# Gated state-space mixer, then top-2 mixture of experts with shared experts

A Trainium2 kernel in raw Bass, and a series of changes to it. Each change is traced through the code, then its result is given.

The kernel projects 1024 tokens, convolves and gates them, and forms the state-space mixing as masked decay matrices for 16 batch and head pairs. It then normalises, scores 8 experts per token and picks two. The tensor engine fills PSUM banks; the scalar and vector engines empty them; the GpSimd engine builds segment weights and issues the indirect DMAs; the sync engine issues the plain loads and stores. Two shared experts run in four units while the vector engine computes the routing. Tokens are then scattered into 23 tiles of 128 slots, pushed through the expert weights in double-buffered tile steps, and gathered back. One block per engine holds all instructions, and explicit semaphore counts order them, including the reuse of `area`, where later buffers lie over earlier ones.

## The inputs

The reference program's inputs, by name, type and shape:

~~~text
L0_attn_u: float32 [4, 256, 256]
L0_attn_in_proj_w: float32 [1156, 256]
L0_attn_conv_w: float32 [640, 4]
L0_attn_conv_b: float32 [640]
L0_attn_A_log: float32 [4]
L0_attn_dt_bias: float32 [4]
L0_attn_D_skip: float32 [4]
L0_attn_norm_w: float32 [512]
L0_attn_o_proj_w: float32 [256, 512]
L0_ffn_w_router: float32 [8, 256]
L0_ffn_wg: float32 [8, 640, 256]
L0_ffn_wu: float32 [8, 640, 256]
L0_ffn_wd: float32 [8, 256, 640]
L0_ffn_sg: float32 [2, 640, 256]
L0_ffn_su: float32 [2, 640, 256]
L0_ffn_sd: float32 [2, 256, 640]
~~~

## The kernel

This version passes the check below.

~~~python
from contextlib import ExitStack
import numpy as np
import concourse.bass as bass
from concourse import mybir
F32 = mybir.dt.float32
I32 = mybir.dt.int32
ALU = mybir.AluOpType
ACT = mybir.ActivationFunctionType
AX = mybir.AxisListType
P = 128
NB, L, DM = 4, 256, 256
TOK = NB * L
NT = TOK // P
KD = DM // P
NH, HD, DS = 4, 128, 64
DI = NH * HD
TAPS = 4
D_PROJ = 2 * DI + 2 * DS + NH
NX = NH + 1
HALF = TOK // 2
NE, TOPK, NSH, FI = 8, 2, 2, 640
FT = FI // P
CH = [(0, 256), (256, 256), (512, 128)]
NC = len(CH)
GU = 2 * FI
EW = KD * GU + FT * DM
DOWN = KD * GU
N_TILES = (TOK * TOPK - NE) // P + NE
SLOTS = N_TILES * P
RMS_EPS, LN_EPS = 1e-6, 1e-5
MAX_EXP = 88.7
NQ = NB * NH
C_ID = 0
C_TRI = C_ID + P
C_STR = C_TRI + 3 * P
C_LOW = C_STR + 2 * P
C_THR = C_LOW + NE * NE
C_TIL = C_THR + NE * NE
C_END = C_TIL + N_TILES
S_CW = 0
S_CB = S_CW + NX * TAPS
S_AL = S_CB + NX
S_DB = S_AL + NH
S_DK = S_DB + NH
S_NW = S_DK + NH
S_WR = S_NW + NH
S_END = S_WR + KD * NE
def gate_column(it):
    for at, width in CH:
        if at <= it * P < at + width:
            return 2 * at + it * P - at, 2 * at + width + it * P - at
    raise AssertionError
def build(nc, uT_d, u_d, inw_d, small_d, consts_d, ow_d, ew_d, out_d):
    ctx = ExitStack()
    with ctx:
        def sb(name, shape, dt=F32):
            return ctx.enter_context(nc.sbuf_tensor(name, shape, dt))
        def sem(name):
            return ctx.enter_context(nc.semaphore(name))
        x_slots = nc.dram_tensor("x_slots", [SLOTS, DM], F32, kind="Internal").ap()
        y_slots = nc.dram_tensor("y_slots", [SLOTS, DM], F32, kind="Internal").ap()
        experts = sb("expert_w", [P, NE * EW])
        shared = sb("shared_w", [P, NSH * EW])
        x1 = sb("x1", [P, NT, DM])
        x1T = sb("x1T", [P, KD, TOK])
        area = sb("area", [P, 8192])
        consts = sb("consts_sb", [P, C_END])
        small = sb("small_sb", [P, S_END])
        zeros = x1T[:, 0, 0:DM]
        vec = sb("vec", [P, 1180])
        FREE_EXPERTS = 3
        at = [FREE_EXPERTS * EW]
        def carve(tensor, width, cursor):
            view = tensor[:, cursor[0]:cursor[0] + width]
            cursor[0] += width
            return view
        uT = carve(experts, KD * TOK, at).rearrange("p (k t) -> p k t", k=KD)
        inw = carve(experts, KD * D_PROJ, at).rearrange("p (k e) -> p k e", k=KD)
        xcv = carve(experts, NX * TOK, at).rearrange("p (c t) -> p c t", c=NX)
        c_low = carve(experts, TOK, at)
        sz = carve(experts, NH * TOK, at).rearrange("p (c t) -> p c t", c=NH)
        xdt = carve(experts, NT * DI, at).rearrange("p (t h d) -> p t h d", t=NT, h=NH)
        res = carve(experts, DM, at)
        assert at[0] <= NE * EW
        at = [0]
        ow = carve(area, NH * DM, at).rearrange("p (h e) -> p h e", h=NH)
        decay = [carve(area, 3 * P, at) for _ in range(2)]
        lseg = [carve(area, 3 * P, at) for _ in range(2)]
        wts = [carve(area, 3 * P, at) for _ in range(2)]
        scores = [carve(area, 3 * P, at) for _ in range(2)]
        yg = [carve(area, NH * L, at).rearrange("p (h t) -> p h t", h=NH) for _ in range(2)]
        ysq = [carve(area, NH * L, at).rearrange("p (h t) -> p h t", h=NH) for _ in range(2)]
        assert at[0] <= 8192
        at = [0]
        acc = carve(area, NT * DM, at).rearrange("p (t d) -> p t d", t=NT)
        loop_at = at[0]
        guT = [carve(area, FT * HALF, at).rearrange("p (i t) -> p i t", i=FT) for _ in range(2)]
        sgate = [carve(area, HALF, at) for _ in range(2)]
        assert at[0] <= 8192
        at = [loop_at]
        xin = [carve(area, DM, at) for _ in range(2)]
        xinT = [carve(area, DM, at).rearrange("p (k t) -> p k t", k=KD) for _ in range(2)]
        sg_t = [carve(area, w, at) for _, w in CH]
        gu_t = [carve(area, FI, at) for _ in range(2)]
        guT_t = [carve(area, FI, at).rearrange("p (i t) -> p i t", i=FT) for _ in range(2)]
        yout = [carve(area, DM, at) for _ in range(2)]
        assert at[0] <= 8192
        at = [0]
        rows = [carve(shared, NT * DM, at).rearrange("p (t d) -> p t d", t=NT) for _ in range(TOPK)]
        assert at[0] <= NSH * EW
        at = [0]
        def v(width, **dims):
            view = carve(vec, width, at)
            return view.rearrange(f"p ({' '.join(dims)}) -> p {' '.join(dims)}", **dims) if dims else view
        dt_x, dt_a, dt_e, dt_u, dt_m, dt_l = (v(NT * NH) for _ in range(6))
        dt_ = v(NT * NH, t=NT, h=NH)
        dA = v(NT * NH, t=NT, h=NH)
        neg_A = v(NH)
        half_neg = v(NT)
        ms = v(NT * NH, t=NT, h=NH)
        rinv = v(NT * NH, t=NT, h=NH)
        stats = v(2 * 6, t=2, s=6)
        mv = v(NT * 2, t=NT, s=2)
        vpe = v(NT)
        rstd = v(NT)
        e_sc = v(NT * NE)
        score = v(NT * NE, t=NT, e=NE)
        rank = v(NT * NE, t=NT, e=NE)
        sel = v(NT * NE, t=NT, e=NE)
        first = v(NT * NE, t=NT, e=NE)
        second = v(NT * NE, t=NT, e=NE)
        picked = v(NT * NE, t=NT, e=NE)
        denom = v(NT)
        wk = [v(NT) for _ in range(TOPK)]
        run = [v(NT * NE, t=NT, e=NE) for _ in range(2)]
        slot = v(NT * NE, t=NT, e=NE)
        slot_f = v(NT)
        tiles_of = v(NE)
        tile_end = v(NE)
        cmp8 = v(NE * NE, i=NE, j=NE)
        til_e = v(N_TILES)
        slot_i = sb("slot_i", [P, TOPK, NT], I32)
        tile_off = sb("tile_off", [1, N_TILES], I32)
        assert at[0] <= 1180
        by_pair = guT[1].rearrange("p i t -> p (i t)")
        beats = by_pair[:, 0:NT * NE * NE].rearrange("p (t i j) -> p t i j", t=NT, i=NE)
        ties = by_pair[:, NT * NE * NE:2 * NT * NE * NE].rearrange("p (t i j) -> p t i j", t=NT, i=NE)
        ended = sb("ended", [P, N_TILES, NE])
        bank = [ctx.enter_context(nc.psum_tensor(f"bank{i}", [P, 512], F32)) for i in range(6)]
        pair_bank = ctx.enter_context(nc.psum_tensor("pair_bank", [P, 1024], F32))
        SEG, YB, TB, MISC = bank[0:2], bank[2:4], bank[4], bank[5]
        RING = 5
        ident = consts[:, C_ID:C_ID + P]
        tri = consts[:, C_TRI:C_TRI + 3 * P]
        ones_strict = consts[:, C_STR:C_STR + 2 * P]
        ones = consts[:, C_STR:C_STR + P]
        low = consts[:, C_LOW:C_LOW + NE * NE].rearrange("p (i j) -> p i j", i=NE)
        thr = consts[:, C_THR:C_THR + NE * NE].rearrange("p (i j) -> p i j", i=NE)
        ld_uT, ld_inw, ld_small, ld_const, ld_u, ld_ow = (
            sem(n) for n in ("ld_uT", "ld_inw", "ld_small", "ld_const", "ld_u", "ld_ow"))
        ld_sh = [sem(f"ld_sh{j}") for j in range(NSH)]
        ld_exp = sem("ld_exp")
        dt_proj = sem("dt_proj")
        proj_ready = sem("proj_ready")
        z_done, tap0_done, conv_done, silu_done = (
            sem(n) for n in ("z_done", "tap0_done", "conv_done", "silu_done"))
        c_moved = [sem(f"c_moved{i}") for i in range(2)]
        dve, act_s, pool_s = sem("dve_step"), sem("act_step"), sem("pool_step")
        dt_in, dt_exp, dt_u_ready, dt_ln, a_exp, da_ready = (
            sem(n) for n in ("dt_in", "dt_exp", "dt_u_ready", "dt_ln", "a_exp", "da_ready"))
        pool_const = sem("pool_const")
        ow_scaled = sem("ow_scaled")
        l_ready, seg_ready, exp_done, w_ready, y_ready, y_read, yg_ready, ysq_ready = (
            sem(n) for n in ("l_ready", "seg_ready", "exp_done", "w_ready", "y_ready", "y_read", "yg_ready",
                             "ysq_ready"))
        tb_ready, tb_free = sem("tb_ready"), sem("tb_free")
        ss_ready, ms_ready, rinv_ready, op_ready, op_free, var_ready, rstd_ready, x1_ready = (
            sem(n) for n in ("ss_ready", "ms_ready", "rinv_ready", "op_ready", "op_free", "var_ready",
                             "rstd_ready", "x1_ready"))
        x1T_psum, x1T_ready = sem("x1T_psum"), sem("x1T_ready")
        logit_ready, logit_clamped, score_exp, sel_ready, prefix_ready, prefix_read, slots_ready, table_ready = (
            sem(n) for n in ("logit_ready", "logit_clamped", "score_exp", "sel_ready", "prefix_ready", "prefix_read",
                             "slots_ready", "table_ready"))
        h_ready, sg_ready, gu_ready, d_ready, d_free = (
            sem(n) for n in ("h_ready", "sg_ready", "gu_ready", "d_ready", "d_free"))
        zeros_ready, zeroed, scattered = sem("zeros_ready"), sem("zeroed"), sem("scattered")
        x_loaded = [sem(f"x_loaded{i}") for i in range(2)]
        y_stored = [sem(f"y_stored{i}") for i in range(2)]
        xt_psum, xt_ready, th_ready, tsg_ready, tgu_ready, gt_psum, gt_ready, ty_psum, ty_ready = (
            sem(n) for n in ("xt_psum", "xt_ready", "th_ready", "tsg_ready", "tgu_ready", "gt_psum",
                             "gt_ready", "ty_psum", "ty_ready"))
        gathered = [sem(f"gathered{t}") for t in range(NT)]
        fvar_ready, frstd_ready, final_ready, out_stored = (
            sem(n) for n in ("fvar_ready", "frstd_ready", "final_ready", "out_stored"))
        proj = [(half, kind, c) for half in range(2)
                for kind, c in [("x", c) for c in range(NX)] + [("z", c) for c in range(NH)]]
        x_before = [sum(k == "x" for _, k, _ in proj[:n + 1]) for n in range(len(proj))]
        z_before = [sum(k == "z" for _, k, _ in proj[:n + 1]) for n in range(len(proj))]
        OP_SLOT = {2 * t + 5: t for t in range(NT)}
        MS_SLOT = {2 * t + 6: t for t in range(NT)}
        RES_SLOT = {2 * t + 7: t for t in range(NT)}
        X1_SLOT = {2 * t + 8: t for t in range(NT)}
        X1T_SLOT = {2 * t + 9: t for t in range(NT)}
        NSLOT = 2 * (NT - 1) + 10
        block = ctx.enter_context(nc.Block())
        @block.sync
        def _(sp):
            sp.dma_start(inw, inw_d).then_inc(ld_inw, 16)
            sp.dma_start(uT, uT_d).then_inc(ld_uT, 16)
            sp.dma_start(small[:, :], small_d).then_inc(ld_small, 16)
            sp.dma_start(consts[:, :], consts_d).then_inc(ld_const, 16)
            sp.dma_start(x1[:, :, :], u_d.rearrange("(t p) d -> p t d", p=P)).then_inc(ld_u, 16)
            sp.dma_start(ow, ow_d).then_inc(ld_ow, 16)
            sp.wait_ge(zeros_ready, 1)
            sp.dma_start(x_slots.rearrange("(s p) d -> p s d", p=P),
                         zeros[:, None, :].to_broadcast([P, N_TILES, DM])).then_inc(zeroed, 16)
            for j in range(NSH):
                sp.dma_start(shared[:, j * EW:(j + 1) * EW], ew_d[NE + j]).then_inc(ld_sh[j], 16)
            for e in range(FREE_EXPERTS):
                sp.dma_start(experts[:, e * EW:(e + 1) * EW], ew_d[e]).then_inc(ld_exp, 16)
            for half in range(2):
                sp.wait_ge(silu_done, NX * (half + 1))
                sp.dma_start(c_low[0:DS, half * HALF:(half + 1) * HALF],
                             xcv[DS:2 * DS, NH, half * HALF:(half + 1) * HALF]).then_inc(c_moved[half], 16)
            sp.wait_ge(x1_ready, NT)
            for e in range(FREE_EXPERTS, NE):
                sp.dma_start(experts[:, e * EW:(e + 1) * EW], ew_d[e]).then_inc(ld_exp, 16)
            def load_tile(s, u):
                sp.dma_start(xin[u], x_slots[bass.ds(s * P, P), :]).then_inc(x_loaded[u], 16)
            def store_tile(s, u):
                sp.wait_ge(ty_ready, s + 1)
                sp.dma_start(y_slots[bass.ds(s * P, P), :], yout[u]).then_inc(y_stored[u], 16)
            sp.wait_ge(scattered, 16 * TOPK * NT)
            sp.wait_ge(d_ready, (2 * NSH - 1) * (NT // 2))
            load_tile(0, 0)
            load_tile(1, 1)
            with sp.Fori(0, N_TILES // 2 - 1) as i:
                for u in range(2):
                    sp.wait_ge(xt_psum, 2 * i + u + 1)
                    load_tile(2 * i + u + 2, u)
                    store_tile(2 * i + u, u)
            sp.wait_ge(xt_psum, N_TILES - 2)
            load_tile(N_TILES - 1, 0)
            for s in range(N_TILES - 3, N_TILES):
                store_tile(s, s % 2)
            for t in range(NT):
                sp.wait_ge(final_ready, t + 1)
                sp.dma_start(out_d[t * P:(t + 1) * P, :], acc[:, t, :]).then_inc(out_stored, 16)
            sp.wait_ge(out_stored, 16 * NT)
        @block.tensor
        def _(pe):
            mm = nc.tensor.matmul
            pe.wait_ge(ld_inw, 16)
            pe.wait_ge(ld_uT, 16)
            for t in range(NT):
                for k in range(KD):
                    last = mm(MISC[:, t * NH:(t + 1) * NH], uT[:, k, t * P:(t + 1) * P],
                              inw[:, k, D_PROJ - NH:D_PROJ], start=(k == 0), stop=(k == KD - 1))
            last.then_inc(dt_proj, 1)
            def ring_free(n):
                if proj[n][1] == "x":
                    pe.wait_ge(conv_done, x_before[n])
                else:
                    pe.wait_ge(z_done, z_before[n])
            for n, (half, kind, c) in enumerate(proj):
                if n >= RING:
                    ring_free(n - RING)
                column = c * P + (DI if kind == "x" else 0)
                for k in range(KD):
                    last = mm(bank[n % RING][:, :], inw[:, k, column:column + P],
                              uT[:, k, half * HALF:(half + 1) * HALF], start=(k == 0), stop=(k == KD - 1))
                last.then_inc(proj_ready, 1)
            def x_rows(b):
                half = b // 2
                pe.wait_ge(silu_done, NX * half + NH)
                for tt in range(2):
                    t = 2 * b + tt
                    if 3 * b + tt:
                        pe.wait_ge(tb_free, 3 * b + tt)
                    for h in range(NH):
                        last = nc.tensor.transpose(TB[:, h * P:(h + 1) * P], xcv[:, h, t * P:(t + 1) * P], ident)
                    last.then_inc(tb_ready, 1)
                pe.wait_ge(silu_done, NX * (half + 1))
                pe.wait_ge(c_moved[half], 16)
                pe.wait_ge(tb_free, 3 * b + 2)
                t0 = b * L
                mm(TB[:, 0:L], xcv[0:DS, NH, t0:t0 + P], c_low[0:DS, t0:t0 + L], start=True, stop=True)
                mm(TB[:, L:L + P], xcv[0:DS, NH, t0 + P:t0 + L], c_low[0:DS, t0 + P:t0 + L],
                   start=True, stop=True).then_inc(tb_ready, 1)
            def segments(q):
                pe.wait_ge(l_ready, 2 * q + 2)
                if q >= 2:
                    pe.wait_ge(exp_done, q - 1)
                s, l = SEG[q % 2], lseg[q % 2]
                mm(s[:, 0:L], l[:, 0:P], tri[:, 0:L], start=True, stop=False)
                mm(s[:, P:L], l[:, P:2 * P], tri[:, 0:P], start=False, stop=True)
                mm(s[:, L:L + P], l[:, 2 * P:3 * P], tri[:, 0:P], start=True, stop=True).then_inc(seg_ready, 1)
            def outputs(q):
                b, h = divmod(q, NH)
                pe.wait_ge(tb_free, 3 * b + 2)
                pe.wait_ge(w_ready, q + 1)
                if q >= 2:
                    pe.wait_ge(y_read, q - 1)
                y, w = YB[q % 2], wts[q % 2]
                mm(y[:, 0:L], xdt[:, 2 * b, h, :], w[:, 0:L], start=True, stop=False)
                mm(y[:, P:L], xdt[:, 2 * b + 1, h, :], w[:, L:L + P], start=False, stop=True).then_inc(y_ready, 1)
            def out_projection(t, transposed):
                b, tt = divmod(t, 2)
                pe.wait_ge(ysq_ready, NH * (b + 1))
                pe.wait_ge(yg_ready, NH * (b + 1))
                if transposed:
                    pe.wait_ge(x1T_ready, transposed)
                if t:
                    pe.wait_ge(ms_ready, t)
                else:
                    pe.wait_ge(dt_in, 1)
                for h in range(NH):
                    last = mm(MISC[:, h:h + 1], ysq[b % 2][:, h, tt * P:(tt + 1) * P], ones[:, 0:1],
                              start=True, stop=True)
                last.then_inc(ss_ready, 1)
                if t:
                    pe.wait_ge(op_free, t)
                else:
                    pe.wait_ge(ow_scaled, 1)
                for h in range(NH):
                    last = mm(pair_bank[:, h * DM:(h + 1) * DM], yg[b % 2][:, h, tt * P:(tt + 1) * P],
                              ow[:, h, :], start=True, stop=True)
                last.then_inc(op_ready, 1)
            def x1_transpose(t, sums_before):
                pe.wait_ge(x1_ready, t + 1)
                pe.wait_ge(ms_ready, sums_before)
                if t:
                    pe.wait_ge(x1T_ready, t)
                for k in range(KD):
                    last = nc.tensor.transpose(MISC[:, k * P:(k + 1) * P], x1[:, t, k * P:(k + 1) * P], ident)
                last.then_inc(x1T_psum, 1)
            pe.wait_ge(ld_const, 16)
            for n in range(len(proj) - RING, len(proj)):
                ring_free(n)
            transposed = 0
            for q in range(NSLOT):
                if q < NQ and q % NH == 0:
                    x_rows(q // NH)
                if q < NQ:
                    segments(q)
                if 1 <= q <= NQ:
                    outputs(q - 1)
                if q in X1T_SLOT:
                    x1_transpose(X1T_SLOT[q], sum(slot < q for slot in OP_SLOT))
                    transposed += 1
                if q in OP_SLOT:
                    out_projection(OP_SLOT[q], transposed)
            pe.wait_ge(x1T_ready, NT)
            for t in range(NT):
                for k in range(KD):
                    last = mm(MISC[:, t * NE:(t + 1) * NE], x1T[:, k, t * P:(t + 1) * P],
                              small[:, S_WR + k * NE:S_WR + (k + 1) * NE], start=(k == 0), stop=(k == KD - 1))
            last.then_inc(logit_ready, 1)
            def shared_down(unit):
                j, th = divmod(unit, 2)
                pe.wait_ge(gu_ready, FT * (unit + 1))
                for tt in range(NT // 2):
                    n = unit * (NT // 2) + tt
                    if n >= 2:
                        pe.wait_ge(d_free, n - 1)
                    for i in range(FT):
                        last = mm(pair_bank[:, (n % 2) * 512:(n % 2) * 512 + DM],
                                  guT[unit % 2][:, i, tt * P:(tt + 1) * P],
                                  shared[:, j * EW + DOWN + i * DM:j * EW + DOWN + (i + 1) * DM],
                                  start=(i == 0), stop=(i == FT - 1))
                    last.then_inc(d_ready, 1)
            for unit in range(2 * NSH):
                j, th = divmod(unit, 2)
                pe.wait_ge(ld_sh[j], 16)
                for i in range(FT):
                    g = unit * FT + i
                    if g >= 2:
                        pe.wait_ge(gu_ready, g - 1)
                    for w, column in enumerate(gate_column(i)):
                        for k in range(KD):
                            base = j * EW + k * GU + column
                            last = mm(bank[2 * (g % 2) + w][:, :], shared[:, base:base + P],
                                      x1T[:, k, th * HALF:(th + 1) * HALF], start=(k == 0), stop=(k == KD - 1))
                    last.then_inc(h_ready, 1)
                    if g == 5:
                        pe.wait_ge(sel_ready, 1)
                        mm(MISC[:, 0:NT * NE], tri[:, 0:P], sel.rearrange("p t e -> p (t e)"), start=True, stop=True)
                        mm(MISC[:, NT * NE:2 * NT * NE], ones, sel.rearrange("p t e -> p (t e)"),
                           start=True, stop=True).then_inc(prefix_ready, 1)
                if unit:
                    shared_down(unit - 1)
            shared_down(2 * NSH - 1)
            def tile_transpose(u, turn):
                pe.wait_ge(x_loaded[u], 16 * turn + 16)
                for k in range(KD):
                    last = nc.tensor.transpose(bank[5][:, k * P:(k + 1) * P], xin[u][:, k * P:(k + 1) * P], ident)
                last.then_inc(xt_psum, 1)
            def tile_hidden(s, u, first=False):
                off = pe.value_load(tile_off[0:1, bass.ds(s, 1)], min_val=0, max_val=(NE - 1) * EW)
                pe.wait_ge(xt_ready, s + 1)
                for c, (a, w) in enumerate(CH):
                    if not first:
                        pe.wait_ge(tgu_ready, NC * s + c - (NC - 1))
                    for k in range(KD):
                        last = mm(bank[c][:, 0:2 * w], xinT[u][:, k, :],
                                  experts[:, bass.ds(off + (k * GU + 2 * a), 2 * w)],
                                  start=(k == 0), stop=(k == KD - 1))
                    last.then_inc(th_ready, 1)
            def tile_gu_transpose(s, u, first=False):
                pe.wait_ge(tgu_ready, NC * s + NC)
                if not first:
                    pe.wait_ge(gt_ready, 2 * s)
                for i in range(FT):
                    to = bank[3][:, i * P:(i + 1) * P] if i < 4 else bank[4][:, 0:P]
                    last = nc.tensor.transpose(to, gu_t[u][:, i * P:(i + 1) * P], ident)
                last.then_inc(gt_psum, 1)
            def tile_down(s, u, first=False):
                off = pe.value_load(tile_off[0:1, bass.ds(s, 1)], min_val=0, max_val=(NE - 1) * EW)
                pe.wait_ge(gt_ready, 2 * s + 2)
                if not first:
                    pe.wait_ge(ty_ready, s)
                for i in range(FT):
                    last = mm(pair_bank[:, 0:DM], guT_t[u][:, i, :],
                              experts[:, bass.ds(off + (DOWN + i * DM), DM)], start=(i == 0), stop=(i == FT - 1))
                last.then_inc(ty_psum, 1)
            def tile_step(s, u, next_turn, first=False, second=False, last=False):
                tile_hidden(s, u, first)
                if not last:
                    tile_transpose(1 - u, next_turn)
                if not first:
                    tile_down(s - 1, 1 - u, first=second)
                tile_gu_transpose(s, u, first)
            pe.wait_ge(table_ready, 1)
            pe.wait_ge(d_free, NT * NSH)
            pe.wait_ge(ld_exp, 16 * NE)
            tile_transpose(0, 0)
            tile_step(0, 0, 0, first=True)
            tile_step(1, 1, 1, second=True)
            tile_step(2, 0, 1)
            with pe.Fori(1, N_TILES // 2 - 1) as i:
                tile_step(2 * i + 1, 1, i + 1)
                tile_step(2 * i + 2, 0, i + 1)
            tile_step(N_TILES - 2, 1, N_TILES // 2)
            tile_step(N_TILES - 1, 0, 0, last=True)
            tile_down(N_TILES - 1, 0)
        @block.scalar
        def _(act):
            do = nc.scalar.activation
            act.wait_ge(ld_small, 16)
            do(neg_A, small[:, S_AL:S_AL + NH], ACT.Exp).then_inc(a_exp, 1)
            act.wait_ge(dt_in, 1)
            do(dt_e, dt_a, ACT.Exp).then_inc(dt_exp, 1)
            act.wait_ge(dt_u_ready, 1)
            do(dt_l, dt_u, ACT.Ln).then_inc(dt_ln, 1)
            for n, (half, kind, c) in enumerate(proj):
                act.wait_ge(proj_ready, n + 1)
                ps, cols = bank[n % RING][:, :], slice(half * HALF, (half + 1) * HALF)
                if kind == "x":
                    tap = S_CW + c * TAPS + TAPS - 1
                    do(xcv[:, c, cols], ps, ACT.Identity, bias=small[:, S_CB + c:S_CB + c + 1],
                       scale=small[:, tap:tap + 1]).then_inc(tap0_done, 1)
                else:
                    do(sz[:, c, cols], ps, ACT.Sigmoid).then_inc(z_done, 1)
                if c == NH - 1 and kind == "z":
                    for m in range(NX):
                        act.wait_ge(conv_done, NX * half + m + 1)
                        do(xcv[:, m, cols], xcv[:, m, cols], ACT.Silu).then_inc(silu_done, 1)
            for q in range(NSLOT):
                if q < NQ:
                    act.wait_ge(seg_ready, q + 1)
                    if q >= 2:
                        act.wait_ge(w_ready, q - 1)
                    do(decay[q % 2], SEG[q % 2][:, 0:3 * P], ACT.Exp).then_inc(exp_done, 1)
                if 2 <= q < NQ + 2:
                    b, h = divmod(q - 2, NH)
                    act.wait_ge(yg_ready, q - 1)
                    if b >= 2:
                        act.wait_ge(ss_ready, 2 * (b - 1))
                    do(ysq[b % 2][:, h, :], yg[b % 2][:, h, :], ACT.Square).then_inc(ysq_ready, 1)
                if q in X1T_SLOT:
                    t = X1T_SLOT[q]
                    if t == 0:
                        act.wait_ge(zeroed, 16)
                    act.wait_ge(x1T_psum, t + 1)
                    do(x1T[:, :, t * P:(t + 1) * P], MISC[:, 0:DM].rearrange("p (k t) -> p k t", k=KD),
                       ACT.Copy).then_inc(x1T_ready, 1)
            act.wait_ge(logit_clamped, 1)
            do(e_sc, e_sc, ACT.Exp).then_inc(score_exp, 1)
            for g in range(2 * NSH * FT):
                act.wait_ge(h_ready, g + 1)
                if g >= 2:
                    act.wait_ge(gu_ready, g - 1)
                do(sgate[g % 2], bank[2 * (g % 2)][:, :], ACT.Silu).then_inc(sg_ready, 1)
            def tile_silu(s):
                for c, (a, w) in enumerate(CH):
                    act.wait_ge(th_ready, NC * s + c + 1)
                    do(sg_t[c], bank[c][:, 0:w], ACT.Silu).then_inc(tsg_ready, 1)
            def tile_columns(s, u):
                act.wait_ge(xt_psum, s + 1)
                do(xinT[u], bank[5][:, 0:DM].rearrange("p (k t) -> p k t", k=KD), ACT.Copy).then_inc(xt_ready, 1)
            def tile_result(s, u, turn):
                act.wait_ge(ty_psum, s + 1)
                if turn is not None:
                    act.wait_ge(y_stored[u], 16 * turn)
                do(yout[u], pair_bank[:, 0:DM], ACT.Copy).then_inc(ty_ready, 1)
            tile_columns(0, 0)
            tile_silu(0)
            tile_columns(1, 1)
            tile_silu(1)
            tile_columns(2, 0)
            tile_result(0, 0, None)
            tile_silu(2)
            tile_columns(3, 1)
            tile_result(1, 1, None)
            with act.Fori(1, N_TILES // 2 - 1) as i:
                tile_silu(2 * i + 1)
                tile_columns(2 * i + 2, 0)
                tile_result(2 * i, 0, i)
                tile_silu(2 * i + 2)
                tile_columns(2 * i + 3, 1)
                tile_result(2 * i + 1, 1, i)
            tile_silu(N_TILES - 2)
            tile_columns(N_TILES - 1, 0)
            tile_result(N_TILES - 3, 0, N_TILES // 2 - 1)
            tile_silu(N_TILES - 1)
            tile_result(N_TILES - 2, 1, N_TILES // 2 - 1)
            tile_result(N_TILES - 1, 0, N_TILES // 2)
        @block.gpsimd
        def _(pool):
            g = nc.gpsimd
            g.memset(zeros, 0.0).then_inc(zeros_ready, 1)
            g.memset(half_neg, -0.5).then_inc(pool_s, 1)
            def weights_of_sum(q):
                b, h = divmod(q, NH)
                if q >= 2:
                    pool.wait_ge(seg_ready, q - 1)
                l = lseg[q % 2]
                g.tensor_scalar(l[:, 0:P], ones_strict[:, P:2 * P], dA[:, 2 * b, h:h + 1], None,
                                ALU.mult).then_inc(l_ready, 1)
                g.tensor_scalar(l[:, P:3 * P], ones_strict, dA[:, 2 * b + 1, h:h + 1], None,
                                ALU.mult).then_inc(l_ready, 1)
            pool.wait_ge(ld_const, 16)
            pool.wait_ge(da_ready, 1)
            pool.wait_ge(pool_s, 1)
            weights_of_sum(0)
            for q in range(NSLOT):
                if q + 1 < NQ:
                    weights_of_sum(q + 1)
                if q in MS_SLOT:
                    t = MS_SLOT[q]
                    pool.wait_ge(ms_ready, t + 1)
                    g.tensor_tensor(rinv[:, t, :], ms[:, t, :], half_neg[:, 0:NH], ALU.pow).then_inc(rinv_ready, 1)
                if q in RES_SLOT:
                    t = RES_SLOT[q]
                    pool.wait_ge(var_ready, t + 1)
                    g.tensor_tensor(rstd[:, t:t + 1], vpe[:, t:t + 1], half_neg[:, 0:1],
                                    ALU.pow).then_inc(rstd_ready, 1)
            pool.wait_ge(slots_ready, TOPK)
            pool.wait_ge(x1_ready, NT)
            pool.wait_ge(zeroed, 16)
            for t in range(NT):
                for k in range(TOPK):
                    g.indirect_dma_start(x_slots, bass.IndirectOffsetOnAxis(ap=slot_i[:, k, t:t + 1], axis=0),
                                         x1[:, t, :], None).then_inc(scattered, 16)
            pool.wait_ge(y_stored[0], 16 * (N_TILES // 2 + 1))
            pool.wait_ge(y_stored[1], 16 * (N_TILES // 2))
            for t in range(NT):
                for k in range(TOPK):
                    g.indirect_dma_start(rows[k][:, t, :], None, y_slots,
                                         bass.IndirectOffsetOnAxis(ap=slot_i[:, k, t:t + 1], axis=0)
                                         ).then_inc(gathered[t], 16)
            pool.wait_ge(fvar_ready, NT)
            g.tensor_tensor(rstd, vpe, half_neg, ALU.pow).then_inc(frstd_ready, 1)
        @block.vector
        def _(vec_e):
            V = nc.vector
            steps = [0]
            def link(instruction):
                steps[0] += 1
                instruction.then_inc(dve, 1)
                vec_e.wait_ge(dve, steps[0])
            def per_head(x, shape):
                return x[:, None, :].to_broadcast(shape)
            vec_e.wait_ge(ld_small, 16)
            vec_e.wait_ge(dt_proj, 1)
            th3 = [P, NT, NH]
            link(V.tensor_tensor(dt_x.rearrange("p (t h) -> p t h", t=NT),
                                 MISC[:, 0:NT * NH].rearrange("p (t h) -> p t h", t=NT),
                                 per_head(small[:, S_DB:S_DB + NH], th3), ALU.add))
            V.scalar_tensor_tensor(dt_a, dt_x, -1.0, dt_x, ALU.mult, ALU.min).then_inc(dt_in, 1)
            vec_e.wait_ge(dt_exp, 1)
            V.tensor_scalar(dt_u, dt_e, 1.0, None, ALU.add).then_inc(dt_u_ready, 1)
            vec_e.wait_ge(dt_u_ready, 1)
            link(V.tensor_scalar(dt_a, dt_u, -1.0, None, ALU.add))
            link(V.tensor_scalar(dt_m, dt_a, 0.0, None, ALU.is_equal))
            link(V.tensor_tensor(dt_a, dt_a, dt_m, ALU.add))
            link(V.reciprocal(dt_a, dt_a))
            link(V.tensor_tensor(dt_a, dt_a, dt_e, ALU.mult))
            vec_e.wait_ge(dt_ln, 1)
            link(V.tensor_tensor(dt_l, dt_l, dt_m, ALU.add))
            link(V.tensor_tensor(dt_l, dt_l, dt_a, ALU.mult))
            link(V.scalar_tensor_tensor(dt_.rearrange("p t h -> p (t h)"), dt_x, 0.0, dt_l, ALU.max, ALU.add))
            vec_e.wait_ge(a_exp, 1)
            V.scalar_tensor_tensor(dA, dt_, -1.0, per_head(neg_A, th3), ALU.mult, ALU.mult).then_inc(da_ready, 1)
            vec_e.wait_ge(ld_ow, 16)
            V.tensor_tensor(ow, ow, small[:, S_NW:S_NW + NH, None].to_broadcast([P, NH, DM]),
                            ALU.mult).then_inc(ow_scaled, 1)
            for n, (half, kind, c) in enumerate(proj):
                if kind != "x":
                    continue
                vec_e.wait_ge(tap0_done, x_before[n])
                raw = bank[n % RING][:, :].rearrange("p (b t) -> p b t", b=2)
                y = xcv[:, c, half * HALF:(half + 1) * HALF].rearrange("p (b t) -> p b t", b=2)
                for d in range(1, TAPS):
                    tap = S_CW + c * TAPS + TAPS - 1 - d
                    step = V.scalar_tensor_tensor(y[:, :, d:], raw[:, :, 0:L - d], small[:, tap:tap + 1],
                                                  y[:, :, d:], ALU.mult, ALU.add)
                    if d < TAPS - 1:
                        link(step)
                    else:
                        step.then_inc(conv_done, 1)
            vec_e.wait_ge(ld_const, 16)
            def x_rows(b):
                for tt in range(2):
                    t = 2 * b + tt
                    vec_e.wait_ge(tb_ready, 3 * b + tt + 1)
                    V.tensor_tensor(xdt[:, t, :, :], TB[:, :].rearrange("p (h d) -> p h d", h=NH),
                                    dt_[:, t, :, None].to_broadcast([P, NH, HD]), ALU.mult).then_inc(tb_free, 1)
                vec_e.wait_ge(tb_ready, 3 * b + 3)
                V.tensor_tensor(scores[b % 2], TB[:, 0:3 * P], tri, ALU.mult).then_inc(tb_free, 1)
            def weights(q):
                if q % NH == 0:
                    vec_e.wait_ge(tb_free, 3 * (q // NH) + 3)
                vec_e.wait_ge(exp_done, q + 1)
                if q >= 2:
                    vec_e.wait_ge(y_ready, q - 1)
                V.tensor_tensor(wts[q % 2], decay[q % 2], scores[(q // NH) % 2], ALU.mult).then_inc(w_ready, 1)
            def gated(q):
                b, h = divmod(q, NH)
                cols = slice(b * L, (b + 1) * L)
                vec_e.wait_ge(y_ready, q + 1)
                if b >= 2:
                    vec_e.wait_ge(op_ready, 2 * (b - 1))
                y = yg[b % 2][:, h, :]
                V.scalar_tensor_tensor(y, xcv[:, h, cols], small[:, S_DK + h:S_DK + h + 1], YB[q % 2][:, 0:L],
                                       ALU.mult, ALU.add).then_inc(y_read, 1)
                vec_e.wait_ge(y_read, q + 1)
                V.tensor_tensor(y, y, sz[:, h, cols], ALU.mult).then_inc(yg_ready, 1)
            def mean_square(t):
                vec_e.wait_ge(ss_ready, t + 1)
                V.tensor_scalar(ms[:, t, :], MISC[:, 0:NH], 1.0 / HD, RMS_EPS, ALU.mult,
                                ALU.add).then_inc(ms_ready, 1)
            def moments(row, t):
                link(V.bn_stats(stats[:, 0, :], row))
                link(V.bn_aggr(mv[:, t, :], stats[:, 0, :]))
                return V.tensor_scalar(vpe[:, t:t + 1], mv[:, t, 1:2], LN_EPS, None, ALU.add)
            def normalise(out, row, t):
                return V.tensor_scalar(out, row, mv[:, t, 0:1], rstd[:, t:t + 1], ALU.subtract, ALU.mult)
            def residual(t):
                if t == 0:
                    vec_e.wait_ge(ld_u, 16)
                vec_e.wait_ge(rinv_ready, t + 1)
                vec_e.wait_ge(op_ready, t + 1)
                for h in range(NH):
                    step = V.scalar_tensor_tensor(res, pair_bank[:, h * DM:(h + 1) * DM], rinv[:, t, h:h + 1],
                                                  res if h else x1[:, t, :], ALU.mult, ALU.add)
                    if h < NH - 1:
                        link(step)
                step.then_inc(op_free, 1)
                vec_e.wait_ge(op_free, t + 1)
                moments(res, t).then_inc(var_ready, 1)
            for q in range(NSLOT):
                if q < NQ and q % NH == 0:
                    x_rows(q // NH)
                if q < NQ:
                    weights(q)
                if 1 <= q <= NQ:
                    gated(q - 1)
                if q in X1_SLOT:
                    t = X1_SLOT[q]
                    vec_e.wait_ge(rstd_ready, t + 1)
                    normalise(x1[:, t, :], res, t).then_inc(x1_ready, 1)
                if q in RES_SLOT:
                    residual(RES_SLOT[q])
                if q in MS_SLOT:
                    mean_square(MS_SLOT[q])
            tij = [P, NT, NE, NE]
            of_tokens = "p t e -> p (t e)"
            vec_e.wait_ge(logit_ready, 1)
            V.tensor_scalar(e_sc, MISC[:, 0:NT * NE], -1.0, MAX_EXP, ALU.mult, ALU.min).then_inc(logit_clamped, 1)
            def compare_scores():
                vec_e.wait_ge(score_exp, 1)
                link(V.tensor_scalar(e_sc, e_sc, 1.0, None, ALU.add))
                link(V.reciprocal(score.rearrange(of_tokens), e_sc))
                V.tensor_tensor(beats, score[:, :, None, :].to_broadcast(tij), score[:, :, :, None].to_broadcast(tij),
                                ALU.is_gt)
                link(V.tensor_tensor(ties, score[:, :, None, :].to_broadcast(tij),
                                     score[:, :, :, None].to_broadcast(tij), ALU.is_equal))
            def rank_scores():
                link(V.tensor_tensor(ties, ties, low[:, None, :, :].to_broadcast(tij), ALU.mult))
                link(V.tensor_tensor(beats, beats, ties, ALU.add))
                link(V.tensor_reduce(rank, beats, AX.X, ALU.add))
                V.tensor_scalar(sel, rank, float(TOPK), None, ALU.is_lt).then_inc(sel_ready, 1)
                V.tensor_scalar(first, rank, 0.0, None, ALU.is_equal)
                link(V.tensor_scalar(second, rank, 1.0, None, ALU.is_equal))
            def weigh():
                vec_e.wait_ge(sel_ready, 1)
                link(V.tensor_tensor(picked, sel, score, ALU.mult))
                link(V.tensor_reduce(denom, picked, AX.X, ALU.add))
                link(V.reciprocal(denom, denom))
                for k, which in enumerate((first, second)):
                    link(V.tensor_tensor(picked, which, score, ALU.mult))
                    link(V.tensor_reduce(wk[k], picked, AX.X, ALU.add))
                    link(V.tensor_tensor(wk[k], wk[k], denom, ALU.mult))
            def prefix(of):
                return MISC[:, of * NT * NE:(of + 1) * NT * NE].rearrange("p (t e) -> p t e", t=NT)
            def count_tokens():
                vec_e.wait_ge(prefix_ready, 1)
                link(V.tensor_copy(run[0], prefix(1)))
                src, dst, d = 0, 1, 1
                while d < NT:
                    V.tensor_copy(run[dst][:, 0:d, :], run[src][:, 0:d, :])
                    link(V.tensor_tensor(run[dst][:, d:, :], run[src][:, d:, :], run[src][:, 0:NT - d, :], ALU.add))
                    src, dst, d = dst, src, 2 * d
                assert src == 1
                ee = [P, NE, NE]
                link(V.tensor_tensor(cmp8, run[1][:, NT - 1, :, None].to_broadcast(ee), thr, ALU.is_gt))
                link(V.tensor_reduce(tiles_of, cmp8, AX.X, ALU.add))
                link(V.tensor_tensor(cmp8, tiles_of[:, None, :].to_broadcast(ee), low, ALU.mult))
                link(V.tensor_reduce(tile_end, cmp8, AX.X, ALU.add))
            def place_tokens():
                link(V.tensor_tensor(slot, prefix(0), run[1], ALU.add))
                link(V.tensor_tensor(slot, slot, prefix(1), ALU.subtract))
                link(V.scalar_tensor_tensor(slot, tile_end[:, None, :].to_broadcast([P, NT, NE]), float(P), slot,
                                            ALU.mult, ALU.add))
                for k, which in enumerate((first, second)):
                    link(V.tensor_tensor(picked, which, slot, ALU.mult))
                    link(V.tensor_reduce(slot_f, picked, AX.X, ALU.add))
                    V.tensor_scalar(slot_i[:, k, :], slot_f, -1.0, None, ALU.add).then_inc(slots_ready, 1)
            def tile_table():
                link(V.tensor_tensor(tile_end, tile_end, tiles_of, ALU.add))
                te = [P, N_TILES, NE]
                link(V.tensor_tensor(ended[:, :, :], consts[:, C_TIL:C_TIL + N_TILES, None].to_broadcast(te),
                                     tile_end[:, None, :].to_broadcast(te), ALU.is_ge))
                link(V.tensor_reduce(til_e, ended[:, :, :], AX.X, ALU.add))
                V.tensor_scalar(tile_off[:, :], til_e[0:1, :], float(NE - 1), float(EW), ALU.min,
                                ALU.mult).then_inc(table_ready, 1)
            after = {0: compare_scores, 1: rank_scores, 2: weigh, 6: count_tokens, 7: place_tokens, 8: tile_table}
            def shared_result(unit):
                j, th = divmod(unit, 2)
                for tt in range(NT // 2):
                    n, t = unit * (NT // 2) + tt, th * (NT // 2) + tt
                    vec_e.wait_ge(d_ready, n + 1)
                    V.tensor_tensor(acc[:, t, :], pair_bank[:, (n % 2) * 512:(n % 2) * 512 + DM],
                                    acc[:, t, :] if j else x1[:, t, :], ALU.add).then_inc(d_free, 1)
            for unit in range(2 * NSH):
                for i in range(FT):
                    n = unit * FT + i
                    vec_e.wait_ge(sg_ready, n + 1)
                    if i == 0 and unit >= 2:
                        vec_e.wait_ge(d_ready, (unit - 1) * (NT // 2))
                    V.tensor_tensor(guT[unit % 2][:, i, :], sgate[n % 2], bank[2 * (n % 2) + 1][:, :],
                                    ALU.mult).then_inc(gu_ready, 1)
                    if n in after:
                        after[n]()
                if unit:
                    shared_result(unit - 1)
            shared_result(2 * NSH - 1)
            def tile_product(s, u):
                for c, (a, w) in enumerate(CH):
                    vec_e.wait_ge(tsg_ready, NC * s + c + 1)
                    V.tensor_tensor(gu_t[u][:, a:a + w], sg_t[c], bank[c][:, w:2 * w], ALU.mult).then_inc(tgu_ready, 1)
                vec_e.wait_ge(gt_psum, s + 1)
                V.tensor_copy(guT_t[u][:, 0:4, :], bank[3][:, :].rearrange("p (i t) -> p i t", i=4)).then_inc(gt_ready, 1)
                V.tensor_copy(guT_t[u][:, 4, :], bank[4][:, 0:P]).then_inc(gt_ready, 1)
            with vec_e.Fori(0, N_TILES // 2) as i:
                tile_product(2 * i, 0)
                tile_product(2 * i + 1, 1)
            tile_product(N_TILES - 1, 0)
            vec_e.wait_ge(d_free, NT * NSH)
            for t in range(NT):
                vec_e.wait_ge(gathered[t], 16 * TOPK)
                for k in range(TOPK):
                    link(V.scalar_tensor_tensor(acc[:, t, :], rows[k][:, t, :], wk[k][:, t:t + 1], acc[:, t, :],
                                                ALU.mult, ALU.add))
                moments(acc[:, t, :], t).then_inc(fvar_ready, 1)
            vec_e.wait_ge(frstd_ready, 1)
            for t in range(NT):
                normalise(acc[:, t, :], acc[:, t, :], t).then_inc(final_ready, 1)
def _constants():
    p, j = np.arange(P)[:, None], np.arange(P)[None, :]
    tri, one = p <= j, np.ones((P, P), bool)
    e = np.arange(NE)
    row = np.concatenate([(e[None, :] < e[:, None]).ravel().astype(np.float32),
                          np.tile(np.arange(NE) * P, NE).astype(np.float32),
                          np.arange(N_TILES).astype(np.float32)])
    parts = [np.eye(P), tri, one, tri, one, p > j, np.broadcast_to(row, (P, row.size))]
    return np.ascontiguousarray(np.concatenate([x.astype(np.float32) for x in parts], axis=1))
def _columns(a, tiles):
    return np.ascontiguousarray(a.reshape(a.shape[0], tiles, P).transpose(2, 1, 0))
def _expert(gate, up, down):
    g, u = _columns(gate, KD), _columns(up, KD)
    cut = [x[:, :, a:a + w] for a, w in CH for x in (g, u)]
    return np.concatenate([np.concatenate(cut, axis=2).reshape(P, KD * GU), _columns(down, FT).reshape(P, FT * DM)],
                          axis=1)
def kernel(**inputs):
    import concourse.bacc as _bacc
    from concourse.bass_utils import run_bass_kernel_spmd as _run
    x = {n.split("_", 2)[2]: np.asarray(a) for n, a in inputs.items()}
    u = x["u"].reshape(TOK, DM)
    tiled = lambda a: a.reshape(NX, P, -1).transpose(1, 0, 2).reshape(P, -1)
    small = np.concatenate([tiled(x["conv_w"]), tiled(x["conv_b"])]
                           + [np.broadcast_to(x[n], (P, NH)) for n in ("A_log", "dt_bias", "D_skip")]
                           + [x["norm_w"].reshape(NH, P).T, _columns(x["w_router"], KD).reshape(P, -1)], axis=1)
    packed = [_expert(x["wg"][e], x["wu"][e], x["wd"][e]) for e in range(NE)]
    packed += [_expert(x["sg"][j], x["su"][j], x["sd"][j]) for j in range(NSH)]
    arrays = {
        "uT": _columns(u, KD),
        "u": np.ascontiguousarray(u),
        "inw": _columns(x["in_proj_w"], KD),
        "small": np.ascontiguousarray(small),
        "consts": _constants(),
        "ow": _columns(x["o_proj_w"], NH),
        "ew": np.stack(packed),
    }
    nc = _bacc.Bacc("TRN2", target_bir_lowering=False, num_devices=1)
    args = [nc.dram_tensor(f"in_{n}", a.shape, F32, kind="ExternalInput").ap() for n, a in arrays.items()]
    out = nc.dram_tensor("out", (TOK, DM), F32, kind="ExternalOutput").ap()
    build(nc, *args, out)
    r = _run(nc, [{f"in_{n}": a for n, a in arrays.items()}], core_ids=[0])
    return r.results[0]["out"].reshape(NB, L, DM)
~~~

## The check

Each version is built for the chip and then run in the instruction-level simulator with its race detector on. The run must end, and the outputs must be finite and agree with the reference within bounds. A version can fail by a data race (a PSUM bank conflict among them), a semaphore race, a deadlock, NaN or inf, wrong values, a read of memory that it has not written, or a refusal by the build. The simulator fills memory that was never written with NaN and refuses most reads of bytes that still belong to an earlier tile.

## Change 1, to the kernel above

~~~diff
--- before.py
+++ after.py
@@ -500,19 +500,12 @@
                 do(xinT[u], bank[5][:, 0:DM].rearrange("p (k t) -> p k t", k=KD), ACT.Copy).then_inc(xt_ready, 1)
             def tile_result(s, u, turn):
                 act.wait_ge(ty_psum, s + 1)
-                if turn is not None:
-                    act.wait_ge(y_stored[u], 16 * turn)
+                act.wait_ge(y_stored[u], 16 * turn)
                 do(yout[u], pair_bank[:, 0:DM], ACT.Copy).then_inc(ty_ready, 1)
             tile_columns(0, 0)
             tile_silu(0)
             tile_columns(1, 1)
-            tile_silu(1)
-            tile_columns(2, 0)
-            tile_result(0, 0, None)
-            tile_silu(2)
-            tile_columns(3, 1)
-            tile_result(1, 1, None)
-            with act.Fori(1, N_TILES // 2 - 1) as i:
+            with act.Fori(0, N_TILES // 2 - 1) as i:
                 tile_silu(2 * i + 1)
                 tile_columns(2 * i + 2, 0)
                 tile_result(2 * i, 0, i)
~~~

The change folds the scalar engine's hand-written first steps of the tile loop into its `Fori`, which now starts at 0, and makes the `y_stored[u]` wait in `tile_result` unconditional. Two things are to be checked: whether the wait at `16 * turn` is satisfied at turn 0 and guards `yout[u]` on later turns, and whether the first pass issues the removed calls in the same order.

`y_stored[u]` is raised only by `store_tile`, by 16 per store, so at turn 0 the wait `act.wait_ge(y_stored[u], 16 * turn)` asks for 0 and passes; no store has read `yout[u]` by then. `act.wait_ge(ty_psum, s + 1)` still stands before it. Slot 0 takes tiles 0, 2, ..., 22 and slot 1 takes tiles 1, 3, ..., 21. Before tile `2 * i` or `2 * i + 1` is written, its slot has had i stores, which is 16·i. The tail passes 10, 10 and 11 for tiles 20, 21 and 22, whose slots have had 10, 10 and 11 stores. Each new store waits on `ty_ready`, which follows this wait, so one slot has one store in flight and the count means that the earlier store has finished reading.

`N_TILES // 2 - 1` is 10, so the loop runs i = 0 to 9. At i = 0 it issues `tile_silu(1)`, `tile_columns(2, 0)`, `tile_result(0, 0, 0)`, `tile_silu(2)`, `tile_columns(3, 1)` and `tile_result(1, 1, 0)`: the six removed calls in their order. Passes 1 to 9 and the tail are unchanged, so every count keeps its meaning.

Verdict: it passes the check.

Result: the version passed the check.

## Change 2, to the kernel above

~~~diff
--- before.py
+++ after.py
@@ -484,8 +484,8 @@
                     act.wait_ge(x1T_psum, t + 1)
                     do(x1T[:, :, t * P:(t + 1) * P], MISC[:, 0:DM].rearrange("p (k t) -> p k t", k=KD),
                        ACT.Copy).then_inc(x1T_ready, 1)
-            act.wait_ge(logit_clamped, 1)
-            do(e_sc, e_sc, ACT.Exp).then_inc(score_exp, 1)
+            act.wait_ge(logit_ready, 1)
+            do(e_sc, MISC[:, 0:NT * NE], ACT.Exp, scale=-1.0).then_inc(score_exp, 1)
             for g in range(2 * NSH * FT):
                 act.wait_ge(h_ready, g + 1)
                 if g >= 2:
~~~

The change has the scalar engine compute the router's `Exp` straight from `MISC` with a scale of -1, waiting on `logit_ready`, while the vector engine's clamp instruction stays. Two things are to be checked: whether `score` stays correct when `Exp` takes logits not limited by `MAX_EXP`, and whether the accesses of both engines to `e_sc` and `MISC` are ordered.

`Exp` now takes -logit from `MISC` through `scale=-1.0`, and `compare_scores` still forms 1 / (1 + `e_sc`), so for moderate logits `score` is the same sigmoid. `MAX_EXP` no longer limits the argument, and a logit under about -88.72 would make `Exp` write inf. That may change values, but only when `Exp` produces one; its operands are accessed before that.

The vector engine still waits `logit_ready` at 1, reads `MISC[:, 0:NT * NE]` and writes 64 columns of `e_sc`. The scalar engine also waits `logit_ready` at 1, reads the same columns and writes the same `e_sc`. One increment releases both. The vector engine raises `logit_clamped`, but no line waits on it now, and `score_exp` holds only vector instructions that come after the clamp.

`MISC` is `bank[5]` on all 128 partitions. The Trainium skill, "PSUM — Partial Sum Buffer", counts two engines reading one bank and quadrant at once as a collision that corrupts reads. The two writes of `e_sc` are unordered too. The accesses race.

Verdict: it fails with a data race.

Result: the version failed with a data race.

~~~text
PsumBankConflict: PSUM bank conflict (core 0): Activation READ(bank5) and the earlier DVE READ(bank5) both use PSUM bank 5, partitions 0-31, and nothing orders them: the earlier instruction is DVE instruction #176 and engine Activation is only synchronized with DVE instructions through #175. Two engines may not access one 2048-byte PSUM bank within the same 32-partition quadrant at the same time, reads included and whether or not their bytes overlap (here partitions 0-127 on DVE and 0-127 on Activation): the bank is one single-ported RAM per partition and the hardware does not arbitrate. On trn2 the NEFF runs to completion and NRT reports TRAINIUM_NC_ERROR_TYPE_PSUM_COLLISION (NRT_EXEC_COMPLETED_WITH_ERR, code 1004), a colliding read can return corrupted data and a colliding Activation or DVE write is mostly dropped; measured for every pairing of a PE write, an Activation read or write and a DVE read or write in one block, clean across quadrants and across banks. Order the two with a semaphore wait, or put them on different banks. (neuron-cc's scheduler fences such pairs, in a pass concourse does not run; Tile serializes the accesses to each PSUM bank.)
[cut]
~~~

## Change 3, to the kernel above

~~~diff
--- before.py
+++ after.py
@@ -231,7 +231,6 @@
                 sp.wait_ge(ty_ready, s + 1)
                 sp.dma_start(y_slots[bass.ds(s * P, P), :], yout[u]).then_inc(y_stored[u], 16)
             sp.wait_ge(scattered, 16 * TOPK * NT)
-            sp.wait_ge(d_ready, (2 * NSH - 1) * (NT // 2))
             load_tile(0, 0)
             load_tile(1, 1)
             with sp.Fori(0, N_TILES // 2 - 1) as i:
~~~

The change removes the sync engine's wait on `d_ready` before the first two `load_tile` calls, leaving the wait on `scattered`. Two things are to be checked: whether every row of `x_slots` has landed before `load_tile` reads it, and whether the last `shared_down` reads of `guT[0]` precede the writes of `xin[0]` and `xin[1]` to the same part of `area`.

The sync engine's DMA zeroes all of `x_slots` and raises `zeroed`; `pool.wait_ge(zeroed, 16)` stands before the first scatter. There are `TOPK * NT` = 16 scatters of 16 each, and `sp.wait_ge(scattered, 16 * TOPK * NT)` asks for all 256. The Trainium skill, "DMA: Bandwidth & Descriptors", lets only the full count mean that data has landed, so the rows are complete when `load_tile` reads them.

`loop_at` is 2048. `guT[0]` covers columns 2048 to 4607 of `area`, `xin[0]` 2048 to 2303 and `xin[1]` 2304 to 2559, so both lie on `guT[0][:, 0, :]`. The scatters rest on `slots_ready`, raised by `place_tokens`, which `after` runs at n = 7. That point has waited `sg_ready` 8, hence `h_ready` 8, the tensor engine's g = 7.

The tensor engine then issues g = 8 and g = 9, and only afterwards `shared_down(0)`, which reads `guT[0]`; unit 2 fills and reads it again later. No remaining wait orders those reads before the load. The DMA into `xin[0]` can overwrite columns that `shared_down(0)` has yet to read, which is a data race.

Verdict: it fails with a data race.

Result: the version failed with a data race.

~~~text
RaceCondition: Single-core race (core 0)
WRITE(area) without proper synchronization with prior op READ(area) which is PE instruction #316, but this WRITE is only synchronized with PE instructions through #302. The current op is SDMA packets on HWDGE queue of SP (qSPDynamicHW) engines 0,1,2,3,4,5,6,7,8,9,10,11,12,13,14,15 (#19 on engine 0).
Prior Instruction I-661 :  PE Matmult out=[dt.float32@pair_bank_set+512:[[1024, 128], [1, 256]]] in=[dt.float32@shared_w_set+2560:[[7680, 128], [1, 256]], dt.float32@area_set+2176:[[8192, 128], [1, 128]]] start_tensor_calc=True stop_tensor_calc=False tile_size=(128, 128) tile_position=(0, 0) 
[cut]
~~~
